# A change to a kernel

A Trainium2 kernel in raw Bass. Each change is traced through the code before it is run; then its result is given, and at the end why.

## The inputs

From the reference program:

~~~python
kernel_name = 'mk_gnn_ffn_d4_gnn_r16_d9afd5'
~~~

The reference program's inputs, by name, type and shape:

~~~text
x: float32 [625, 512]
src: int32 [20000]
dst: int32 [20000]
edge_type_32: int32 [20000]
edge_weight: float32 [20000]
edge_weight1: float32 [20000, 1]
L0_gnn_weight: float32 [8, 512, 512]
L0_gnn_bias: float32 [512]
L0_ffn_Wg: float32 [512, 16]
L0_ffn_bg: float32 [16]
L0_ffn_We: float32 [16, 512, 512]
L0_ffn_be: float32 [16, 512]
L1_gnn_W_conv: float32 [512, 128]
L1_gnn_b_conv: float32 [128]
L1_gnn_W_lin: float32 [128, 512]
L1_gnn_b_lin: float32 [512]
L1_ffn_gate_weight: float32 [1, 512, 8]
L1_ffn_experts: float32 [8, 512, 512]
L2_gnn_bases: float32 [8, 512, 512]
L2_gnn_w_comp: float32 [32, 8]
L2_gnn_h_bias: float32 [512]
L2_ffn_W_ih: float32 [4, 2048, 512]
L2_ffn_W_hh: float32 [4, 2048, 512]
L2_ffn_b_ih: float32 [4, 2048]
L2_ffn_b_hh: float32 [4, 2048]
L2_ffn_W_sel: float32 [4, 1536]
L2_ffn_b_sel: float32 [4]
L3_gnn_W1: float32 [512, 1024]
L3_gnn_att_src1: float32 [4, 256]
L3_gnn_att_dst1: float32 [4, 256]
L3_gnn_b1: float32 [1024]
L3_gnn_W2: float32 [1024, 1024]
L3_gnn_att_src2: float32 [4, 256]
L3_gnn_att_dst2: float32 [4, 256]
L3_gnn_b2: float32 [1024]
L3_gnn_fcW: float32 [1024, 512]
L3_gnn_fcb: float32 [512]
L3_ffn_r_w1: float32 [512, 128]
L3_ffn_r_b1: float32 [128]
L3_ffn_r_w2: float32 [128, 3]
L3_ffn_r_b2: float32 [3]
L3_ffn_wq0: float32 [512, 512]
L3_ffn_wk0: float32 [512, 512]
L3_ffn_wv0: float32 [512, 512]
L3_ffn_wo0: float32 [512, 512]
L3_ffn_wq1: float32 [512, 512]
L3_ffn_wk1: float32 [512, 256]
L3_ffn_wv1: float32 [512, 256]
L3_ffn_wo1: float32 [512, 512]
L3_ffn_wq2: float32 [512, 512]
L3_ffn_wk2: float32 [512, 64]
L3_ffn_wv2: float32 [512, 64]
L3_ffn_wo2: float32 [512, 512]
~~~

## The kernel

This version passes the check below. Parts that the changes do not touch are left out, as marked.

~~~python
from contextlib import ExitStack
import concourse.bass as bass
from concourse import mybir
from concourse.alu_op_type import AluOpType as ALU
F32 = mybir.dt.float32
F16 = mybir.dt.float16
BF16 = mybir.dt.bfloat16
U32 = mybir.dt.uint32
I32 = mybir.dt.int32
ACT = mybir.ActivationFunctionType
X_AXIS = mybir.AxisListType.X
RMAX = bass.bass_isa.ReduceOp.absmax
N = 625
D = 512
R = 125
NT = N // R
KC = D // 128
# ... lines 18 to 24 left out
def allocate(nc, ctx, I):
    B = Buffers()
    B.I = I
    def sb(name, shape, dt):
        return ctx.enter_context(nc.sbuf_tensor(name, shape, dt))
    def sem(name):
        return ctx.enter_context(nc.semaphore(name))
    B.x = sb("x", [R, NT, D], F32)
    B.xn_full = sb("xn", [128, NT * D], F32)
    B.xn = B.xn_full[0:R, :].rearrange("p (j d) -> p j d", j=NT)
    B.xnT = sb("xnT", [128, KC * N], F32)
    B.ident = sb("ident", [128, 128], F32)
    B.iota_h = sb("iota_h", [R, N], F16)
    B.iota_f = sb("iota_f", [R, N], F32)
    B.ones = sb("ones", [128, 128], F32)
    B.zero = sb("zero", [128, 512], BF16)
    B.srci = sb("srci", [R, ET], I32)
    B.w = sb("w", [R, ET], F32)
    B.srcf = sb("srcf", [R, ET], F32)
    B.dstf = sb("dstf", [R, ET], F32)
    B.cnt = sb("cnt", [R, NT, N], F32)
    B.wdeg = sb("wdeg", [R, NT], F32)
    B.stats = sb("ln_stats_sb", [R, NT, 6], F32)
    B.mv = sb("ln_mv", [R, NT, 2], F32)
    B.var = sb("ln_var_sb", [R, NT], F32)
    B.root = sb("ln_root", [R, NT], F32)
    B.rstd = sb("ln_rstd_sb", [R, NT], F32)
    B.bank = [ctx.enter_context(nc.psum_tensor(f"bank{i}", [128, 512], F32)) for i in range(8)]
    B.ln_stats, B.ln_aggr, B.ln_rstd, B.ln_norm, B.ln_turn, B.ln_xnT, B.ln_var, B.ln_sqrt = [
        sem(n) for n in ("ln_stats", "ln_aggr", "ln_rstd", "ln_norm", "ln_turn", "ln_xnT", "ln_var", "ln_sqrt")]
    B.ln_calls = 0
    return B
def load_constants(nc, B):
    I = B.I
    with ExitStack() as ctx:
        loaded = ctx.enter_context(nc.semaphore("const_loaded"))
        block = ctx.enter_context(nc.Block())
        @block.sync
        def _(sp):
            sp.dma_start(B.x[:], I["x"].rearrange("(j p) d -> p j d", p=R)).then_inc(loaded, 16)
            sp.dma_start(B.ident[:], I["c_ident"]).then_inc(loaded, 16)
            sp.wait_ge(loaded, 32)
        @block.vector
        def _(dve):
            nc.vector.memset(B.ones[:], 1.0)
            nc.vector.memset(B.zero[:], 0.0)
        @block.gpsimd
        def _(pool):
            nc.gpsimd.iota(B.iota_f[:], [[1, N]], base=0, channel_multiplier=0,
                           allow_small_or_imprecise_dtypes=True)
            nc.gpsimd.iota(B.iota_h[:], [[1, N]], base=0, channel_multiplier=0,
                           allow_small_or_imprecise_dtypes=True)
# ... lines 77 to 107 left out
        def _(pe):
            for j in range(NT):
                pe.wait_ge(B.ln_norm, base + j + 1)
                for c in range(KC):
                    t = nc.tensor.transpose(B.bank[j][:, c * R:(c + 1) * R],
                                            B.xn[:, j, c * 128:(c + 1) * 128], B.ident[0:R, 0:R])
                t.then_inc(B.ln_turn, 1)
        @block.scalar
        def _(act):
            act.wait_ge(B.ln_var, call + 1)
            nc.scalar.activation(B.root[:], B.var[:], ACT.Sqrt).then_inc(B.ln_sqrt, 1)
            for j in range(NT):
                act.wait_ge(B.ln_turn, base + j + 1)
                nc.scalar.copy(B.xnT[:].rearrange("p (c n) -> p c n", c=KC)[:, :, j * R:(j + 1) * R],
                               B.bank[j][:, 0:KC * R].rearrange("p (c n) -> p c n", c=KC)).then_inc(B.ln_xnT, 1)
def count_edges(nc, ctx, B):
    I = B.I
    def sb(name, shape, dt):
        return here.enter_context(nc.sbuf_tensor(name, shape, dt))
    def sem(name):
        return nc.alloc_semaphore(name)
    (loaded, cast, wsplit, hot_ready, hot_used, wcols, done) = [
        sem("cnt_" + n) for n in "loaded cast wsplit hot_ready hot_used wcols done".split()]
    evac = sem("cnt_evac")
    S = N + 3
    TAIL = S - 512
    with ExitStack() as here:
# ... lines 135 to 139 left out
        block = here.enter_context(nc.Block())
# ... lines 141 to 143 left out
        def _(sp):
            for dst, name in ((B.srci, "src"), (dsti, "dst"), (B.w, "edge_weight")):
                sp.dma_start(dst[:], I[name].rearrange("(p k) -> p k", p=R)).then_inc(loaded, 16)
        @block.vector
        def _(dve):
# ... lines 149 to 174 left out
            for m in range(NT):
                nc.vector.tensor_copy(B.cnt[:, m, 0:512], B.bank[m][0:R, :]).then_inc(evac, 1)
                nc.vector.tensor_copy(B.cnt[:, m, 512:N], tail(m)[:, 0:N - 512]).then_inc(evac, 1)
                nc.vector.tensor_reduce(B.wdeg[:, m:m + 1], tail(m)[:, N - 512:TAIL], X_AXIS, ALU.add).then_inc(evac, 1)
# ... lines 179 to 195 left out
def chebyshev(nc, ctx, B):
    I = B.I
    K = I["L0_gnn_weight"].shape[0]
    def sb(name, shape, dt):
        return here.enter_context(nc.sbuf_tensor(name, shape, dt))
    def sem(name):
        return nc.alloc_semaphore(name)
    (w_loaded0, w_loaded1, bias_loaded, deg_done, dinv_step, row_done, lap_step, xw_done, prod_done, b_ready,
     half_ready, w_used, fin, root_done, rsqrt_step) = [sem("cheb_" + n) for n in (
         "w_loaded0 w_loaded1 bias_loaded deg_done dinv_step row_done lap_step xw_done prod_done b_ready "
         "half_ready w_used fin root_done rsqrt_step").split()]
    w_loaded = (w_loaded0, w_loaded1)
    xnT = B.xnT[:].rearrange("p (c n) -> p c n", c=KC)
    with ExitStack() as here:
# ... lines 210 to 219 left out
        block = here.enter_context(nc.Block())
        @block.sync
        def _(sp):
            sp.dma_start(bias[:], I["L0_gnn_bias"].rearrange("(a d) -> a d", a=1)).then_inc(bias_loaded, 16)
            for i, k in enumerate(reversed(range(K))):
                if i >= 2:
                    sp.wait_ge(w_used, i - 1)
                sp.dma_start(wk[:, i % 2], I["L0_gnn_weight"][k].rearrange("(c p) n -> p c n", p=128)
                             ).then_inc(w_loaded[i % 2], 16)
# ... lines 229 to 276 left out
        def _(act):
            act.wait_ge(dinv_step, 3)
            nc.scalar.activation(root[:], deg[:], ACT.Sqrt).then_inc(root_done, 1)
        @block.tensor
        def _(pe):
# ... lines 282 to 293 left out
            for i, k in enumerate(reversed(range(K))):
                pe.wait_ge(w_loaded[i % 2], 16 * (i // 2 + 1))
# ... lines 296 to 322 left out
def route_expert(nc, ctx, B):
    I = B.I
    EX = I["L0_ffn_Wg"].shape[1]
    def sb(name, shape, dt):
        return here.enter_context(nc.sbuf_tensor(name, shape, dt))
    def sem(name):
        return nc.alloc_semaphore(name)
    (g_loaded, e_loaded, mean_ready, logit_done, top_step, exp_done, picked, gate_ready, gate_wide, gate_kept,
     prod_done) = [sem("route_" + n) for n in (
         "g_loaded e_loaded mean_ready logit_done top_step exp_done picked gate_ready gate_wide gate_kept "
         "prod_done").split()]
    xnT = B.xnT[:].rearrange("p (c n) -> p c n", c=KC)
    with ExitStack() as here:
# ... lines 336 to 338 left out
        be = sb("route_be", [1, D], F32)
# ... lines 340 to 351 left out
        block = here.enter_context(nc.Block())
        @block.sync
        def _(sp):
            sp.dma_start(wg[:], I["L0_ffn_Wg"].rearrange("(c p) e -> p c e", p=128)).then_inc(g_loaded, 16)
            sp.dma_start(bg[:], I["L0_ffn_bg"].rearrange("(a e) -> a e", a=1)).then_inc(g_loaded, 16)
            sp.wait_ge(picked, 1)
            e = sp.value_load(pick[0:1, 0:1], min_val=0, max_val=EX - 1)
            sp.dma_start(we[:], I["L0_ffn_We"].rearrange("e (c p) n -> p (e c) n", p=128)[:, bass.ds(e * KC, KC), :]
                         ).then_inc(e_loaded, 16)
            sp.dma_start(be[:], I["L0_ffn_be"][bass.ds(e, 1), :]).then_inc(e_loaded, 16)
        @block.vector
        def _(dve):
            nc.vector.tensor_reduce(total[:], xnT, X_AXIS, ALU.add).then_inc(top_step, 1)
# ... lines 365 to 386 left out
        def _(act):
            act.wait_ge(top_step, 4)
            nc.scalar.activation(score[:], logit[:], ACT.Exp, bias=neg_top[:], accum_out=total_e[:]
                                 ).then_inc(exp_done, 1)
        @block.tensor
        def _(pe):
# ... lines 393 to 403 left out
            for m in range(NT):
                o = B.bank[m][0:R, :]
                nc.tensor.matmul(o, B.ones[0:1, 0:R], be[:], start=True, stop=False)
                for c in range(KC):
                    last = nc.tensor.matmul(o, xnT[:, c, m * R:(m + 1) * R], we[:, c, :], start=False,
# ... lines 409 to 413 left out
def gcn(nc, ctx, B):
    I = B.I
    H = I["L1_gnn_W_conv"].shape[1]
    def sb(name, shape, dt):
        return here.enter_context(nc.sbuf_tensor(name, shape, dt))
    def sem(name):
        return nc.alloc_semaphore(name)
    (loaded, deg_step, root_done, rsqrt_step, h_done, h_scaled, h_stored, idx_kept, hot_ready,
     hot_used, agg_done, agg_kept, bias_ready, bias_done, out_done) = [sem("gcn_" + n) for n in (
         "loaded deg_step root_done rsqrt_step h_done h_scaled h_stored idx_kept hot_ready "
         "hot_used agg_done agg_kept bias_ready bias_done out_done").split()]
    gathered = [sem(f"gcn_gathered{i}") for i in range(SLOTS)]
    idx_ready = [sem(f"gcn_idx_ready{i}") for i in range(SLOTS // LOT)]
    h_dram = nc.dram_tensor("gcn_h_rows", (N, H), F32, kind="Internal").ap()
    xnT = B.xnT[:].rearrange("p (c n) -> p c n", c=KC)
    with ExitStack() as here:
        wc = sb("gcn_wc", [128, KC, H], F32)
        wl = sb("gcn_wl", [H, D], F32)
        bc = sb("gcn_bc", [H, 1], F32)
        bl = sb("gcn_bl", [1, D], F32)
# ... lines 434 to 444 left out
        block = here.enter_context(nc.Block())
        @block.sync
        def _(sp):
            sp.dma_start(wc[:], I["L1_gnn_W_conv"].rearrange("(c p) h -> p c h", p=128)).then_inc(loaded, 16)
            sp.dma_start(wl[:], I["L1_gnn_W_lin"]).then_inc(loaded, 16)
            sp.dma_start(bc[:], I["L1_gnn_b_conv"].rearrange("(h a) -> h a", a=1)).then_inc(loaded, 16)
            sp.dma_start(bl[:], I["L1_gnn_b_lin"].rearrange("(a d) -> a d", a=1)).then_inc(loaded, 16)
            sp.wait_ge(h_scaled, NT)
            sp.dma_start(h_dram.rearrange("(j p) h -> p j h", p=R), h[:]).then_inc(h_stored, 16)
        @block.gpsimd
        def _(pool):
            pool.wait_ge(h_stored, 16)
            with pool.Fori(1, ET // SLOTS + 1) as g:
                for i in range(SLOTS):
                    if i % LOT == 0:
                        pool.wait_ge(h_stored, 16)
# ... lines 461 to 466 left out
        def _(dve):
# ... lines 468 to 477 left out
            for m in range(NT):
                dve.wait_ge(h_done, m + 1)
# ... lines 480 to 511 left out
        def _(act):
            act.wait_ge(deg_step, 3)
            nc.scalar.activation(root[:], deg[:], ACT.Sqrt).then_inc(root_done, 1)
        @block.tensor
        def _(pe):
            pe.wait_ge(loaded, 64)
            for m in range(NT):
                for c in range(KC):
                    last = nc.tensor.matmul(B.bank[2 + m][0:R, 0:H], xnT[:, c, m * R:(m + 1) * R], wc[:, c, :],
                                            start=(c == 0), stop=(c == KC - 1))
                last.then_inc(h_done, 1)
# ... lines 523 to 549 left out
def choose_experts(nc, ctx, B):
    I = B.I
# ... lines 552 to 554 left out
    def sb(name, shape, dt):
        return here.enter_context(nc.sbuf_tensor(name, shape, dt))
    def sem(name):
        return nc.alloc_semaphore(name)
    (g_loaded, w_loaded0, w_loaded1, logit_done, step, sum_done, gates_ready, gatesT_done, pick_step, taken_ready,
     taken_done, prod_done, added) = [sem("choose_" + n) for n in (
         "g_loaded w_loaded0 w_loaded1 logit_done step sum_done gates_ready gatesT_done pick_step taken_ready "
         "taken_done prod_done added").split()]
    w_loaded = (w_loaded0, w_loaded1)
    xnT = B.xnT[:].rearrange("p (c n) -> p c n", c=KC)
    with ExitStack() as here:
        wg = sb("choose_wg", [128, KC, EX], F32)
        we = sb("choose_we", [128, 2, KC, D], F32)
# ... lines 568 to 579 left out
        block = here.enter_context(nc.Block())
        def over_n(ap):
            return ap.rearrange("p (a e) -> p a e", a=1).to_broadcast((R, NT, EX))
        def over_e(ap):
            return ap.rearrange("p (j a) -> p j a", a=1).to_broadcast((R, NT, EX))
        @block.sync
        def _(sp):
            sp.dma_start(wg[:], I["L1_ffn_gate_weight"].rearrange("a (c p) e -> p (a c) e", p=128)
                         ).then_inc(g_loaded, 16)
            for e in range(EX):
                if e >= 2:
                    sp.wait_ge(prod_done, NT * (e - 1))
                sp.dma_start(we[:, e % 2], I["L1_ffn_experts"][e].rearrange("(c p) n -> p c n", p=128)
                             ).then_inc(w_loaded[e % 2], 16)
        @block.vector
        def _(dve):
# ... lines 596 to 599 left out
            for it in range(SINKHORN_ITERS):
                dve.wait_ge(sum_done, it + 1)
                nc.vector.tensor_reduce(by_e[:], B.bank[6][0:R, 0:NT * EX].rearrange("p (j e) -> p e j", j=NT),
                                        X_AXIS, ALU.add).then_inc(step, 1)
# ... lines 604 to 608 left out
                nc.vector.tensor_reduce(by_n[:], gates[:], X_AXIS, ALU.add).then_inc(step, 1)
# ... lines 610 to 632 left out
            nc.vector.tensor_reduce(last_e[:], order[:], X_AXIS, ALU.max).then_inc(pick_step, 1)
# ... lines 634 to 650 left out
        def _(pe):
            pe.wait_ge(g_loaded, 16)
            for m in range(NT):
                for c in range(KC):
                    last = nc.tensor.matmul(B.bank[5][0:R, m * EX:(m + 1) * EX], xnT[:, c, m * R:(m + 1) * R],
# ... lines 656 to 660 left out
                                 gates[:].rearrange("p j e -> p (j e)"), start=True, stop=True
                                 ).then_inc(sum_done, 1)
            pe.wait_ge(gates_ready, SINKHORN_ITERS + 1)
            for m in range(NT):
                o = B.bank[0][0:EX, m * R:(m + 1) * R] if m < 4 else B.bank[1][0:EX, 0:R]
                last = nc.tensor.transpose(o, gates[:, m, :], B.ident[0:R, 0:R])
            last.then_inc(gatesT_done, 1)
            pe.wait_ge(taken_ready, 1)
            for m in range(NT):
                last = nc.tensor.transpose(B.bank[2][0:R, m * EX:(m + 1) * EX], taken[:, m * R:(m + 1) * R],
                                           B.ident[0:EX, 0:EX])
            last.then_inc(taken_done, 1)
            for e in range(EX):
                pe.wait_ge(w_loaded[e % 2], 16 * (e // 2 + 1))
                for m in range(NT):
                    i = e * NT + m
                    if i >= 8:
                        pe.wait_ge(added, i - 7)
                    elif i == 0:
                        pe.wait_ge(pick_step, 4 + 2 * ROUNDS)
                    for c in range(KC):
                        last = nc.tensor.matmul(B.bank[i % 8][0:R, :], xnT[:, c, m * R:(m + 1) * R],
                                                we[:, e % 2, c, :], start=(c == 0), stop=(c == KC - 1))
                    last.then_inc(prod_done, 1)
GROUP = 16
L2_BASES = 8
def relational(nc, ctx, B):
    with nc.sbuf_tensor("rel_largest", [128, L2_BASES + 2], F32) as largest:
# ... lines 689 to 694 stand in the diff
    NR = I["c_w_compT"].shape[1]
# ... lines 696 to 720 stand in the diff
        mix = sb("rel_mix", [128, GROUP, NR], F32)
        ho = sb("rel_h_sb", [128, 3, Q, D], F32)
# ... lines 723 to 836 stand in the diff
    NR = I["c_w_compT"].shape[1]
    NB = L2_BASES
    def sb(name, shape, dt):
        return here.enter_context(nc.sbuf_tensor(name, shape, dt))
    def sem(name):
        return nc.alloc_semaphore(name)
    (loaded, idx_step, max_step, max_all, scale_step, norm_ready, hi_ready, lo_ready, hot_ready, used, bias_done,
     done) = [sem("sum_" + n) for n in (
         "loaded idx_step max_step max_all scale_step norm_ready hi_ready lo_ready hot_ready used bias_done "
         "done").split()]
    gathered = [sem(f"sum_gathered{i}") for i in range(SLOTS)]
    idx_ready = [sem(f"sum_idx_ready{i}") for i in range(SLOTS // LOT)]
    with ExitStack() as here:
        et = sb("sum_et", [R, ET], I32)
        norm = sb("sum_norm", [R, ET], F32)
        bias = sb("sum_bias", [1, D], F32)
        idxf = sb("sum_idxf", [R, ET], F32)
        idx_all = sb("sum_idx_all", [R, ET + AHEAD * LOT], I32)
        idx = sb("sum_idx", [R, SLOTS], I32)
        rows = sb("sum_rows", [R, SLOTS, D], F32)
        parts = sb("sum_parts", [R, BUFS, 2, D], F16)
        hot = sb("sum_hot", [R, BUFS, N], F16)
        mx = sb("sum_mx", [128, 3], F32)
        mxa = sb("sum_mxa", [128, 3], F32)
        bound = sb("sum_bound", [128, 1], F32)
        expo = sb("sum_expo", [128, 1], I32)
        code = sb("sum_code", [128, 2], I32)
        bits = sb("sum_bits", [128, 2], I32)
        scale, inv = bits[0:R, 0:1].bitcast(F32), bits[0:R, 1:2].bitcast(F32)
        block = here.enter_context(nc.Block())
        @block.sync
        def _(sp):
            sp.dma_start(et[:], I["edge_type_32"].rearrange("(p k) -> p k", p=R)).then_inc(loaded, 16)
            sp.dma_start(norm[:], I["edge_weight1"].rearrange("(p k) a -> p (k a)", p=R)).then_inc(loaded, 16)
            sp.dma_start(bias[:], I["L2_gnn_h_bias"].rearrange("(a d) -> a d", a=1)).then_inc(loaded, 16)
        @block.gpsimd
        def _(pool):
            pool.wait_ge(max_step, 4)
            nc.gpsimd.partition_all_reduce(mxa[:], mx[:], 128, RMAX).then_inc(max_all, 1)
            with pool.Fori(1, ET // SLOTS + 1) as g:
                for i in range(SLOTS):
# ... lines 878 to 880 left out
                    nc.gpsimd.indirect_dma_start(
                        out=rows[:, i, :], out_offset=None, in_=B.rel_h,
# ... lines 883 to 885 left out
        def _(dve):
# ... lines 887 to 890 left out
            nc.vector.scalar_tensor_tensor(out=idxf[:], in0=B.srcf[:], scalar=float(NR), in1=idxf[:],
# ... lines 892 to 898 left out
            nc.vector.tensor_reduce(B.largest[0:R, NB + 1:NB + 2], norm[:], X_AXIS, ALU.max,
                                    apply_absolute_value=True).then_inc(max_step, 1)
            nc.vector.tensor_reduce(mx[:, 0:1], B.largest[:, 0:NB], X_AXIS, ALU.max).then_inc(max_step, 1)
            nc.vector.tensor_copy(mx[:, 1:2], B.largest[:, NB:NB + 1]).then_inc(max_step, 1)
            dve.wait_ge(max_step, 1)
            nc.vector.tensor_copy(mx[:, 2:3], B.largest[:, NB + 1:NB + 2]).then_inc(max_step, 1)
            dve.wait_ge(max_all, 1)
            nc.vector.scalar_tensor_tensor(out=bound[:], in0=mxa[:, 0:1], scalar=float(NB * D), in1=mxa[:, 1:2],
# ... lines 907 to 980 left out
GC = D // 128 * 4
# ... lines 982 to 995 left out
def lstm(nc, ctx, B):
    with ExitStack() as here:
        def sb(name, shape, dt):
            return here.enter_context(nc.sbuf_tensor("lstm_" + name, shape, dt))
        L = Buffers()
# ... lines 1001 to 1005 left out
        L.h = B.xnT
# ... lines 1007 to 1009 left out
def lstm_inputs(nc, ctx, B, L):
    I = B.I
    def sb(name, shape, dt):
        return here.enter_context(nc.sbuf_tensor("xg_" + name, shape, dt))
    def sem(name):
        return nc.alloc_semaphore("xg_" + name)
    (b_loaded, w_bias, bias_step, bias_stored, counts_kept, done, hi_ready, rest_ready, mid_ready, lo_ready, lx_done,
     lx_kept, lx_stored, max_step, max_all, scale_step, scale_ready, high_ready, low_ready) = [sem(n) for n in (
         "b_loaded w_bias bias_step bias_stored counts_kept done hi_ready rest_ready mid_ready lo_ready lx_done "
         "lx_kept lx_stored max_step max_all scale_step scale_ready high_ready low_ready").split()]
    w_loaded = [sem(f"w_loaded{i}") for i in range(2)]
    piece_loaded = [sem(f"piece_loaded{i}") for i in range(PIECES)]
    stored = [sem(f"stored{i}") for i in range(4)]
# ... lines 1023 to 1025 left out
    B.xg = nc.dram_tensor("lstm_xg", (GROUPS, STEPS, 3, 512), BF16, kind="Internal").ap()
    B.bias = nc.dram_tensor("lstm_bias", (GROUPS, 3, 512), BF16, kind="Internal").ap()
    B.lx = nc.dram_tensor("lstm_lx", (STEPS, CELLS), F32, kind="Internal").ap()
    B.cnt_kept = nc.dram_tensor("lstm_cnt", (R, NT, N), F32, kind="Internal").ap()
    xnT = B.xnT[:].rearrange("p (c n) -> p c n", c=KC)
# ... lines 1031 to 1036 left out
    split = L.raw[:].bitcast(F16).rearrange("p n (a k) -> p n a k", a=2)
    with ExitStack() as here:
# ... lines 1039 to 1049 left out
        block = here.enter_context(nc.Block())
        @block.sync
        def _(sp):
# ... lines 1053 to 1056 left out
            sp.dma_start(w[:, 0], I["c_w_ih"][0]).then_inc(w_loaded[0], 16)
            sp.dma_start(B.cnt_kept, B.cnt[:]).then_inc(counts_kept, 16)
            sp.dma_start(w[:, 1], I["c_w_ih"][1]).then_inc(w_loaded[1], 16)
# ... lines 1060 to 1064 left out
            for n in range(2, GROUPS):
                sp.wait_ge(done, NT * (n - 1))
                sp.dma_start(w[:, n % 2], I["c_w_ih"][n]).then_inc(w_loaded[n % 2], 16)
# ... lines 1068 to 1087 left out
        def _(dve):
# ... lines 1089 to 1098 left out
            def take_max(p):
                dve.wait_ge(piece_loaded[p], 16)
                nc.vector.tensor_reduce(mx[:, p:p + 1], L.raw[:, SHIFT + p * PER:SHIFT + (p + 1) * PER, :].rearrange(
                    "p n k -> p (n k)"), X_AXIS, ALU.max, apply_absolute_value=True).then_inc(max_step, 1)
# ... lines 1103 to 1116 left out
            def take_low(n):
                dve.wait_ge(high_ready, n + 1)
                nc.vector.scalar_tensor_tensor(out=split[:, n, 1, :], in0=L.raw[:, n + SHIFT, :], scalar=scale,
# ... lines 1120 to 1133 left out
            for i in range(TILES + 1):
# ... lines 1135 to 1138 left out
                if i == FIRST_MAX + 2 * PIECES:
                    dve.wait_ge(max_step, PIECES)
                    nc.vector.tensor_reduce(mx1[:], mx[:], X_AXIS, ALU.max).then_inc(max_step, 1)
# ... lines 1142 to 1152 left out
        def _(act):
            def keep_hi(i):
# ... lines 1155 to 1159 left out
                nc.scalar.copy(parts[:, i % 4, 0], B.bank[i % 6][0:R, :]).then_inc(hi_ready, 1)
            def keep_mid(i):
                act.wait_ge(rest_ready, i + 1)
                nc.scalar.copy(parts[:, i % 4, 1], rest[:, i % 2]).then_inc(mid_ready, 1)
# ... lines 1164 to 1179 left out
        def _(pe):
            for i in range(TILES):
                n, m = i // NT, i % NT
                if m == 0:
                    pe.wait_ge(w_loaded[n % 2], 16 * (n // 2 + 1))
# ... lines 1185 to 1198 left out
def lstm_steps(nc, ctx, B, L):
    I = B.I
    def sb(name, shape, dt):
        return here.enter_context(nc.sbuf_tensor("step_" + name, shape, dt))
    def sem(name):
        return nc.alloc_semaphore("step_" + name)
    (lx_loaded, counts_back, init, cleared, rows_loaded, rows_ready, bias_loaded, xg_loaded, injected, input_score_ready, score_done, top_ready, picked,
     done_f, done_g, done_i, done_o, summed_f, summed_g, summed_i, summed_o, sig_f, sig_i, tanh_g, sig_o, fc_ready,
     ig_ready, c_ready, tc_ready, h_weight_ready, h_ready, h_hi_ready, h_lo_ready, h_kept) = [sem(n) for n in (
# ... lines 1208 to 1218 left out
    with ExitStack() as here:
# ... lines 1220 to 1233 left out
        block = here.enter_context(nc.Block())
# ... lines 1235 to 1258 left out
        def _(pool):
            def keep(t, n):
                pool.wait_ge(h_ready, n)
                nc.gpsimd.tensor_copy(L.h[:, bass.ds(t * 4, 4)], state[:, 4:8]).then_inc(h_kept, 1)
            keep(0, 1)
            with pool.Fori(1, STEPS) as t:
                keep(t, t + 1)
        @block.scalar
        def _(act):
            def activate(n, ahead=True, last=False):
# ... lines 1269 to 1279 left out
                if ahead:
                    nc.scalar.copy(input_score[:], L.lx[:, bass.ds(n * CELLS, CELLS)]).then_inc(input_score_ready, 1)
# ... lines 1282 to 1362 left out
        def _(dve):
# ... lines 1364 to 1377 left out
            def weigh_h(n):
                dve.wait_ge(sig_o, n)
                nc.vector.tensor_tensor(h_weight[:], L.wsel[:, :, 4:8], act_out[:, 12:16].rearrange(
                    "p (a k) -> p a k", a=1).to_broadcast((128, CELLS, KC)), ALU.mult).then_inc(h_weight_ready, 1)
# ... lines 1382 to 1436 left out
def add_hidden(nc, ctx, B, L):
    turned = nc.alloc_semaphore("hidden_turned")
# ... lines 1439 to 1441 left out
        def _(pe):
            for m in range(NT):
                for c in range(KC):
                    last = nc.tensor.transpose(B.bank[m][0:R, c * 128:(c + 1) * 128], h[:, m * R:(m + 1) * R, c],
                                               B.ident[:])
                last.then_inc(turned, 1)
        @block.vector
        def _(dve):
            for m in range(NT):
                dve.wait_ge(turned, m + 1)
                for c in range(KC):
                    x = B.x[:, m, :].rearrange("p (q c r) -> p q c r", q=4, c=KC)[:, :, c, :]
                    nc.vector.scalar_tensor_tensor(
                        out=x, in0=B.bank[m][0:R, c * 128:(c + 1) * 128].rearrange("p (q r) -> p q r", q=4),
                        scalar=1.0 / H_SCALE, in1=x, op0=ALU.mult, op1=ALU.add)
# ... lines 1457 to 1459 left out
def graph_attention(nc, ctx, B):
    I = B.I
    with ExitStack() as here:
        def sb(name, shape, dt):
            return here.enter_context(nc.sbuf_tensor(name, shape, dt))
# ... lines 1465 to 1471 left out
        xnT = B.xnT[:].rearrange("p (c n) -> p c n", c=KC)
# ... lines 1473 to 1481 left out
        def _(sp):
            sp.dma_start(G.sel[:], B.I["c_sel4"].rearrange("h (a r) -> h a r", a=HEADS)).then_inc(loaded, 16)
            sp.wait_ge(loaded, 16)
        @block.vector
        def _(dve):
            for m in range(NT):
                d = B.cnt[:, m, m * R:(m + 1) * R]
                nc.vector.tensor_tensor(d, d, B.ident[0:R, 0:R], ALU.add).then_inc(looped, 1)
            for m in range(NT):
                dve.wait_ge(looped, m + 1)
                nc.vector.tensor_scalar(G.absent[:, m, :], B.cnt[:, m, :], 0.0, -BIG, ALU.is_equal, ALU.mult)
def gat_layer(nc, ctx, B, G, layer, inT, kc):
    I = B.I
    def sb(name, shape, dt):
        return here.enter_context(nc.sbuf_tensor(f"gat{layer}_" + name, shape, dt))
    def sem(name):
        return nc.alloc_semaphore(f"gat{layer}_" + name)
    (w_loaded, v_loaded, h_done, h_kept, step, a_ready, aT_done, aT_ready, row_done, e_ready, leaked, masked, top_ready,
     exp_ready, p_ready, p_turned, pT_kept_a, pT_kept_v, out_done, scaled, kept) = [sem(n) for n in (
         "w_loaded v_loaded h_done h_kept step a_ready aT_done aT_ready row_done e_ready leaked masked top_ready "
         "exp_ready p_ready p_turned pT_kept_a pT_kept_v out_done scaled kept").split()]
    with ExitStack() as here:
# ... lines 1504 to 1519 left out
        block = here.enter_context(nc.Block())
# ... lines 1521 to 1525 left out
        def _(sp):
            sp.dma_start(w[:], I[f"L3_gnn_W{layer}"].rearrange("(c p) n -> p c n", p=128)).then_inc(w_loaded, 16)
            for i, name in enumerate(("src", "dst")):
                sp.dma_start(att[:, i, :], I[f"L3_gnn_att_{name}{layer}"].rearrange("(a h) d -> a (h d)", a=1)
                             .to_broadcast((R, HH))).then_inc(v_loaded, 16)
            sp.dma_start(bias[:], I[f"L3_gnn_b{layer}"].rearrange("(a d) -> a d", a=1).to_broadcast((R, HH))
                         ).then_inc(v_loaded, 16)
        @block.tensor
        def _(pe):
            pe.wait_ge(w_loaded, 16)
            for m in range(NT):
                for half in range(2):
# ... lines 1538 to 1544 left out
                    last.then_inc(h_done, 1)
# ... lines 1546 to 1587 left out
        def _(act):
            for m in range(NT):
                for half in range(2):
                    i = 2 * m + half
                    act.wait_ge(h_done, i + 1)
                    nc.scalar.copy(G.h[:, m, half * 512:(half + 1) * 512], B.bank[i % 8][0:R, :]).then_inc(h_kept, 1)
# ... lines 1594 to 1631 left out
        def _(dve):
            dve.wait_ge(v_loaded, 48)
            for m in range(NT):
                dve.wait_ge(h_kept, 2 * m + 2)
                for i in range(2):
# ... lines 1637 to 1640 left out
                    nc.vector.tensor_reduce(a[:, i, m, :], prod[:, i, :].rearrange("p (h d) -> p h d", h=HEADS),
                                            X_AXIS, ALU.add).then_inc(a_ready, 1)
# ... lines 1643 to 1651 left out
            def row_max(i):
# ... lines 1653 to 1655 left out
                nc.vector.tensor_reduce(top[:, i % 2:i % 2 + 1], em[:, i % 2, :], X_AXIS, ALU.max).then_inc(top_ready, 1)
# ... lines 1657 to 1696 left out
        def _(pool):
            for i, (hd, m) in enumerate(TILES):
                pool.wait_ge(leaked, i + 1)
                if i >= 2:
                    pool.wait_ge(exp_ready, i - 1)
                nc.gpsimd.tensor_tensor(em[:, i % 2, :], leaky[:, i % 2, :], G.absent[:, m, :], ALU.add
                                        ).then_inc(masked, 1)
def gat_turn(nc, ctx, B, G, layer):
    turned, kept_a, kept_v = [nc.alloc_semaphore(f"gat_turn{layer}_{n}")
                              for n in ("turned", "kept_a", "kept_v")]
    C = HH // 128
    with nc.Block() as block:
        @block.tensor
        def _(pe):
            for c in range(C):
                if c >= 4:
                    pe.wait_ge(kept_a, c - 3)
                    pe.wait_ge(kept_v, c - 3)
# ... lines 1715 to 1720 left out
        def _(act):
            for c in range(C):
                act.wait_ge(turned, c + 1)
                nc.scalar.copy(G.outT[:, c, 0:500], B.bank[2 * (c % 4)][:, 0:500]).then_inc(kept_a, 1)
        @block.vector
        def _(dve):
            for c in range(C):
                dve.wait_ge(turned, c + 1)
                nc.vector.tensor_copy(G.outT[:, c, 500:N], B.bank[2 * (c % 4) + 1][:, 0:R]).then_inc(kept_v, 1)
def gat_head(nc, ctx, B, G):
    I = B.I
# ... lines 1732 to 1736 left out
        block = here.enter_context(nc.Block())
        @block.sync
        def _(sp):
            sp.dma_start(w[:], I["L3_gnn_fcW"].rearrange("(c p) n -> p c n", p=128)).then_inc(loaded, 16)
            sp.dma_start(bias[:], I["L3_gnn_fcb"].rearrange("(a d) -> a d", a=1)).then_inc(loaded, 16)
        @block.tensor
        def _(pe):
            pe.wait_ge(loaded, 32)
            for m in range(NT):
                nc.tensor.matmul(B.bank[m][0:R, :], B.ones[0:1, 0:R], bias[:], start=True, stop=False)
                for c in range(C):
                    last = nc.tensor.matmul(B.bank[m][0:R, :], G.outT[:, c, m * R:(m + 1) * R], w[:, c, :],
                                            start=False, stop=(c == C - 1))
                last.then_inc(done, 1)
        @block.vector
        def _(dve):
            for m in range(NT):
                dve.wait_ge(done, m + 1)
                nc.vector.tensor_tensor(B.x[:, m, :], B.x[:, m, :], B.bank[m][0:R, :], ALU.add)
# ... lines 1756 to 1758 left out
def routed_attention(nc, ctx, B):
    I = B.I
    NK = len(KV)
    def sb(name, shape, dt):
        return here.enter_context(nc.sbuf_tensor("att_" + name, shape, dt))
    def sem(name):
        return nc.alloc_semaphore("att_" + name)
# ... lines 1766 to 1771 left out
    STAGES = 3
    w_loaded = [sem(f"w_loaded{i}") for i in range(STAGES)]
    xnT = B.xnT[:].rearrange("p (c n) -> p c n", c=KC)
# ... lines 1775 to 1807 left out
        block = here.enter_context(nc.Block())
# ... lines 1809 to 2040 left out
        def _(sp):
            sp.dma_start(out.rearrange("(j p) d -> p j d", p=R), B.x[:]).then_inc(stored, 16)
            sp.wait_ge(stored, 16)
def program(nc, I, out):
    with ExitStack() as ctx:
        B = allocate(nc, ctx, I)
# ... lines 2047 to 2094 left out
~~~

## The check

Each version is built for the chip and then run in the instruction-level simulator with its race detector on. The run must end, and the outputs must be finite and agree with the reference within bounds. A version can fail by a data race, a semaphore race, a deadlock, NaN or inf, wrong values, a read of memory that it has not written, or a refusal by the build. The simulator fills memory that was never written with NaN and refuses most reads of bytes that still belong to an earlier tile.

## Change 1, to the kernel above

~~~diff
--- before.py
+++ after.py
@@ -689,6 +689,10 @@
         B.largest = largest
         relational_rows(nc, ctx, B)
         relational_sum(nc, ctx, B)
+def rows_of(m):
+    return min(128, N - 128 * m)
+def groups_of(m):
+    return range(8 * m, min(8 * m + 8, N // GROUP))
 def relational_rows(nc, ctx, B):
     I = B.I
     NB = I["L2_gnn_bases"].shape[0]
@@ -696,25 +700,32 @@
     NG = N // GROUP
     QN = 128 // NR
     Q = GROUP // QN
+    LAST = NT - 1
+    BANKS = 8
     def sb(name, shape, dt):
         return here.enter_context(nc.sbuf_tensor(name, shape, dt))
     def sem(name):
         return nc.alloc_semaphore(name)
-    (w_loaded0, w_loaded1, comp_loaded, mix_ready, z_done, z_kept_a, z_kept_v, z_loaded, h_done, h_kept_a,
-     h_kept_v, last_kept, last_stored, base_looked) = [sem("rel_" + n) for n in (
-         "w_loaded0 w_loaded1 comp_loaded mix_ready z_done z_kept_a z_kept_v z_loaded h_done h_kept_a "
-         "h_kept_v last_kept last_stored base_looked").split()]
-    w_loaded = (w_loaded0, w_loaded1)
-    z_stored = [sem(f"rel_z_stored{i}") for i in range(2)]
+    (comp_loaded, mix_ready, filled, kept_v, kept_a, z_loaded, last_stored, base_looked) = [sem("rel_" + n) for n in (
+        "comp_loaded mix_ready filled kept_v kept_a z_loaded last_stored base_looked").split()]
+    w_loaded = [sem(f"rel_w_loaded{b}") for b in range(NB)]
+    z_stored = [sem(f"rel_z_stored{i}") for i in range(4)]
     h_stored = [sem(f"rel_h_stored{i}") for i in range(3)]
-    z_dram = nc.dram_tensor("rel_z", (NB, N, D), F32, kind="Internal").ap()
+    z_dram = nc.dram_tensor("rel_z", (NG + 1, NB, GROUP, D), F32, kind="Internal").ap()
     B.rel_h = nc.dram_tensor("rel_h", (N * NR, D), F32, kind="Internal").ap()
     xnT = B.xnT[:].rearrange("p (c n) -> p c n", c=KC)
+    def z_turn(m, b):
+        return b if m == 0 else NB + (m - 1) * (NB + 8 * Q) + b
+    def h_turn(g, q):
+        m = g // 8
+        return (NB + m * (NB + 8 * Q) + (NB if m < LAST else 0)) + (g % 8) * Q + q
+    LAST_TURN = h_turn(NG - 1, Q - 1) + 1
     with ExitStack() as here:
-        wb = sb("rel_bases", [128, 2, KC, D], F32)
-        z = sb("rel_z_sb", [R, 2, NT, D], F32)
-        zg = sb("rel_zg", [128, NG, D], F32)
+        wb = sb("rel_bases", [128, NB, KC, D], F32)
+        z = sb("rel_z_sb", [128, 4, D], F32)
+        zg = sb("rel_zg", [128, 2, 8, D], F32)
         z_last = sb("rel_z_last", [NB, D], F32)
+        h_last = sb("rel_h_last", [NR, D], F32)
         compT = sb("rel_compT", [NB, NR], F32)
         comp_rep = sb("rel_comp_rep", [128, NR], F32)
         same = sb("rel_same", [128, GROUP], F32)
@@ -723,114 +734,156 @@
         block = here.enter_context(nc.Block())
         @block.sync
         def _(sp):
+            def z_rows(m, b):
+                j = z_turn(m, b)
+                sp.wait_ge(kept_a if j % 2 else kept_v, j // 2 + 1)
+                full = len(groups_of(m)) * GROUP
+                sp.dma_start(z_dram[8 * m:8 * m + len(groups_of(m)), b], z[0:full, b % 4, :]
+                             ).then_inc(z_stored[b % 4], 16)
+                if m == LAST:
+                    sp.dma_start(z_dram[NG, b, 0:1, :], z[full:full + 1, b % 4, :]).then_inc(z_stored[b % 4], 16)
+            def z_groups(m):
+                k = len(groups_of(m))
+                for i in range(4):
+                    sp.wait_ge(z_stored[i], 16 * (NB // 4) * (m + 1 + (1 if m == LAST else 0)))
+                sp.dma_start(zg[:, m % 2, 0:k, :], z_dram[8 * m:8 * m + k].rearrange("g b i d -> (b i) g d")
+                             ).then_inc(z_loaded, 16)
+                if m == LAST:
+                    sp.dma_start(z_last[:], z_dram[NG, :, 0, :]).then_inc(z_loaded, 16)
+            def h_rows(g):
+                sp.wait_ge(kept_v, h_turn(g, Q - 2) // 2 + 1)
+                sp.wait_ge(kept_a, h_turn(g, Q - 1) // 2 + 1)
+                sp.dma_start(B.rel_h[g * GROUP * NR:(g + 1) * GROUP * NR, :].rearrange("(q p) d -> p q d", p=128),
+                             ho[:, g % 3]).then_inc(h_stored[g % 3], 16)
+            sp.dma_start(wb[:, 0], I["L2_gnn_bases"][0].rearrange("(c p) n -> p c n", p=128)).then_inc(w_loaded[0], 16)
+            sp.dma_start(wb[:, 1], I["L2_gnn_bases"][1].rearrange("(c p) n -> p c n", p=128)).then_inc(w_loaded[1], 16)
             sp.dma_start(same[:], I["c_same16"]).then_inc(comp_loaded, 16)
             sp.dma_start(compT[:], I["c_w_compT"]).then_inc(comp_loaded, 16)
+            for b in range(2, NB):
+                sp.dma_start(wb[:, b], I["L2_gnn_bases"][b].rearrange("(c p) n -> p c n", p=128)
+                             ).then_inc(w_loaded[b], 16)
             for b in range(NB):
                 sp.dma_start(comp_rep[b * GROUP:(b + 1) * GROUP, :],
                              I["c_w_compT"][b:b + 1, :].to_broadcast((GROUP, NR))).then_inc(comp_loaded, 16)
-            for b in range(NB):
-                if b >= 2:
-                    sp.wait_ge(z_done, NT * (b - 1))
-                    sp.wait_ge(base_looked, b)
-                sp.dma_start(wb[:, b % 2], I["L2_gnn_bases"][b].rearrange("(c p) n -> p c n", p=128)
-                             ).then_inc(w_loaded[b % 2], 16)
-            for g in range(NG):
-                i = g % 3
-                sp.wait_ge(h_kept_a, g + 1)
-                sp.wait_ge(h_kept_v, g + 1)
-                sp.dma_start(B.rel_h[g * GROUP * NR:(g + 1) * GROUP * NR, :].rearrange("(q p) d -> p q d", p=128),
-                             ho[:, i]).then_inc(h_stored[i], 16)
-            sp.wait_ge(last_kept, 1)
-            sp.dma_start(B.rel_h[NG * GROUP * NR:N * NR, :], z[0:NR, 0, 0, :]).then_inc(last_stored, 16)
+            for m in range(NT):
+                for b in range(NB):
+                    z_rows(m, b)
+                z_groups(m)
+                if m >= 1:
+                    for g in groups_of(m - 1):
+                        h_rows(g)
+            for g in groups_of(LAST):
+                h_rows(g)
+            sp.wait_ge(kept_v if LAST_TURN % 2 == 0 else kept_a, LAST_TURN // 2 + 1)
+            sp.dma_start(B.rel_h[NG * GROUP * NR:N * NR, :], h_last[:]).then_inc(last_stored, 16)
             sp.wait_ge(last_stored, 16)
             for i in range(3):
                 sp.wait_ge(h_stored[i], 16 * ((NG - 1 - i) // 3 + 1))
-        @block.gpsimd
-        def _(pool):
-            for b in range(NB):
-                pool.wait_ge(z_kept_a, 2 * (b + 1))
-                pool.wait_ge(z_kept_v, 3 * (b + 1))
-                pool.dma_start(z_dram[b].rearrange("(j p) d -> p j d", p=R), z[:, b % 2]).then_inc(z_stored[b % 2], 16)
-                pool.wait_ge(z_stored[b % 2], 16 * (b // 2 + 1))
-                pool.dma_start(zg[b * GROUP:(b + 1) * GROUP, :, :],
-                               z_dram[b, 0:NG * GROUP, :].rearrange("(g n) d -> n g d", n=GROUP)
-                               ).then_inc(z_loaded, 16)
-            pool.dma_start(z_last[:], z_dram[:, NG * GROUP, :]).then_inc(z_loaded, 16)
+        def z_free(eng, m, b):
+            j = NB * m + b
+            if j >= 4:
+                twice = 1 if j - 4 >= NB * LAST else 0
+                eng.wait_ge(z_stored[b % 4], 16 * (j // 4 + twice))
         @block.vector
         def _(dve):
-            nc.vector.memset(B.largest[:], 0.0).then_inc(base_looked, 1)
-            dve.wait_ge(comp_loaded, 16 * (2 + NB))
-            dve.wait_ge(base_looked, 1)
-            nc.vector.tensor_reduce(B.largest[:, NB:NB + 1], comp_rep[:], X_AXIS, ALU.max, apply_absolute_value=True)
-            nc.vector.tensor_tensor(mix[:], same[:].rearrange("p (i a) -> p i a", a=1).to_broadcast((128, GROUP, NR)),
-                                    comp_rep[:].rearrange("p (a r) -> p a r", a=1).to_broadcast((128, GROUP, NR)),
-                                    ALU.mult).then_inc(mix_ready, 1)
-            for b in range(NB):
-                dve.wait_ge(w_loaded[b % 2], 16 * (b // 2 + 1))
-                nc.vector.tensor_reduce(B.largest[:, b:b + 1], wb[:, b % 2].rearrange("p c n -> p (c n)"), X_AXIS,
-                                        ALU.max, apply_absolute_value=True).then_inc(base_looked, 1)
-                if b >= 2:
-                    dve.wait_ge(z_stored[b % 2], 16 * (b // 2))
-                for m in range(0, NT, 2):
-                    dve.wait_ge(z_done, NT * b + m + 1)
-                    nc.vector.tensor_copy(z[:, b % 2, m, :], B.bank[(NT * b + m) % 8][0:R, :]).then_inc(z_kept_v, 1)
-            for g in range(NG):
+            def keep_z(m, b):
+                j = z_turn(m, b)
+                z_free(dve, m, b)
+                dve.wait_ge(filled, j + 1)
+                nc.vector.tensor_copy(z[0:rows_of(m), b % 4, :], B.bank[j % BANKS][0:rows_of(m), :]
+                                      ).then_inc(kept_v, 1)
+            def keep_h(g, q):
+                j = h_turn(g, q)
                 if g >= 3:
                     dve.wait_ge(h_stored[g % 3], 16 * (g // 3))
-                dve.wait_ge(h_done, 2 * g + 1)
-                for q in (0, 1):
-                    last = nc.vector.tensor_copy(ho[:, g % 3, q, :], B.bank[(g % 2) * Q + q][:])
-                last.then_inc(h_kept_v, 1)
-            dve.wait_ge(h_done, 2 * NG + 1)
-            nc.vector.tensor_copy(z[0:NR, 0, 0, :], B.bank[(NG % 2) * Q][0:NR, :]).then_inc(last_kept, 1)
+                dve.wait_ge(filled, j + 1)
+                nc.vector.tensor_copy(ho[:, g % 3, q, :], B.bank[j % BANKS][:]).then_inc(kept_v, 1)
+            def look(b):
+                dve.wait_ge(w_loaded[b], 16)
+                nc.vector.tensor_reduce(B.largest[:, b:b + 1], wb[:, b].rearrange("p c n -> p (c n)"), X_AXIS,
+                                        ALU.max, apply_absolute_value=True)
+            nc.vector.memset(B.largest[:], 0.0).then_inc(base_looked, 1)
+            dve.wait_ge(base_looked, 1)
+            for m in range(NT):
+                for b in range(0, NB, 2):
+                    keep_z(m, b)
+                    if m == 0:
+                        look(b)
+                        look(b + 1)
+                if m == 0:
+                    dve.wait_ge(comp_loaded, 16 * (2 + NB))
+                    nc.vector.tensor_reduce(B.largest[:, NB:NB + 1], comp_rep[:], X_AXIS, ALU.max,
+                                            apply_absolute_value=True)
+                    nc.vector.tensor_tensor(
+                        mix[:], same[:].rearrange("p (i a) -> p i a", a=1).to_broadcast((128, GROUP, NR)),
+                        comp_rep[:].rearrange("p (a r) -> p a r", a=1).to_broadcast((128, GROUP, NR)),
+                        ALU.mult).then_inc(mix_ready, 1)
+                if m >= 1:
+                    for g in groups_of(m - 1):
+                        for q in range(0, Q, 2):
+                            keep_h(g, q)
+            for g in groups_of(LAST):
+                for q in range(0, Q, 2):
+                    keep_h(g, q)
+            dve.wait_ge(filled, LAST_TURN + 1)
+            nc.vector.tensor_copy(h_last[:], B.bank[LAST_TURN % BANKS][0:NR, :]).then_inc(kept_v, 1)
         @block.scalar
         def _(act):
-            for b in range(NB):
-                if b >= 2:
-                    act.wait_ge(z_stored[b % 2], 16 * (b // 2))
-                for m in range(1, NT, 2):
-                    act.wait_ge(z_done, NT * b + m + 1)
-                    nc.scalar.copy(z[:, b % 2, m, :], B.bank[(NT * b + m) % 8][0:R, :]).then_inc(z_kept_a, 1)
-            for g in range(NG):
+            def keep_z(m, b):
+                j = z_turn(m, b)
+                z_free(act, m, b)
+                act.wait_ge(filled, j + 1)
+                nc.scalar.copy(z[0:rows_of(m), b % 4, :], B.bank[j % BANKS][0:rows_of(m), :]).then_inc(kept_a, 1)
+            def keep_h(g, q):
+                j = h_turn(g, q)
                 if g >= 3:
                     act.wait_ge(h_stored[g % 3], 16 * (g // 3))
-                act.wait_ge(h_done, 2 * g + 2)
-                for q in (2, 3):
-                    last = nc.scalar.copy(ho[:, g % 3, q, :], B.bank[(g % 2) * Q + q][:])
-                last.then_inc(h_kept_a, 1)
+                act.wait_ge(filled, j + 1)
+                nc.scalar.copy(ho[:, g % 3, q, :], B.bank[j % BANKS][:]).then_inc(kept_a, 1)
+            for m in range(NT):
+                for b in range(1, NB, 2):
+                    keep_z(m, b)
+                if m >= 1:
+                    for g in groups_of(m - 1):
+                        for q in range(1, Q, 2):
+                            keep_h(g, q)
+            for g in groups_of(LAST):
+                for q in range(1, Q, 2):
+                    keep_h(g, q)
         @block.tensor
         def _(pe):
-            for b in range(NB):
-                pe.wait_ge(w_loaded[b % 2], 16 * (b // 2 + 1))
-                for m in range(NT):
-                    i = NT * b + m
-                    if i >= 8:
-                        pb, pm = (i - 8) // NT, (i - 8) % NT
-                        if pm % 2:
-                            pe.wait_ge(z_kept_a, 2 * pb + pm // 2 + 1)
-                        else:
-                            pe.wait_ge(z_kept_v, 3 * pb + pm // 2 + 1)
+            def bank_free(j):
+                if j >= BANKS:
+                    pe.wait_ge(kept_a if j % 2 else kept_v, (j - BANKS) // 2 + 1)
+            def multiply(m):
+                for b in range(NB):
+                    j = z_turn(m, b)
+                    if m == 0:
+                        pe.wait_ge(w_loaded[b], 16)
+                    bank_free(j)
                     for c in range(KC):
-                        last = nc.tensor.matmul(B.bank[i % 8][0:R, :], xnT[:, c, m * R:(m + 1) * R],
-                                                wb[:, b % 2, c, :], start=(c == 0), stop=(c == KC - 1))
-                    last.then_inc(z_done, 1)
-            pe.wait_ge(mix_ready, 1)
-            pe.wait_ge(z_kept_a, 2 * NB)
-            pe.wait_ge(z_kept_v, 3 * NB)
-            pe.wait_ge(z_loaded, 16 * (NB + 1))
-            for g in range(NG):
-                if g >= 2:
-                    pe.wait_ge(h_kept_v, g - 1)
-                    pe.wait_ge(h_kept_a, g - 1)
-                for q in range(Q):
-                    last = nc.tensor.matmul(B.bank[(g % 2) * Q + q][:],
-                                            mix[:, q * QN:(q + 1) * QN, :].rearrange("p i r -> p (i r)"),
-                                            zg[:, g, :], start=True, stop=True)
-                    if q % 2:
-                        last.then_inc(h_done, 1)
-            pe.wait_ge(h_kept_v, NG - 1)
-            nc.tensor.matmul(B.bank[(NG % 2) * Q][0:NR, :], compT[:], z_last[:], start=True, stop=True
-                             ).then_inc(h_done, 1)
+                        last = nc.tensor.matmul(B.bank[j % BANKS][0:rows_of(m), :],
+                                                xnT[:, c, 128 * m:128 * m + rows_of(m)], wb[:, b, c, :],
+                                                start=(c == 0), stop=(c == KC - 1))
+                    last.then_inc(filled, 1)
+            def combine(m):
+                pe.wait_ge(mix_ready, 1)
+                pe.wait_ge(z_loaded, 16 * (m + 1 + (1 if m == LAST else 0)))
+                for g in groups_of(m):
+                    for q in range(Q):
+                        j = h_turn(g, q)
+                        bank_free(j)
+                        nc.tensor.matmul(B.bank[j % BANKS][:],
+                                         mix[:, q * QN:(q + 1) * QN, :].rearrange("p i r -> p (i r)"),
+                                         zg[:, m % 2, g % 8, :], start=True, stop=True).then_inc(filled, 1)
+            multiply(0)
+            for m in range(1, NT):
+                multiply(m)
+                combine(m - 1)
+            combine(LAST)
+            bank_free(LAST_TURN)
+            nc.tensor.matmul(B.bank[LAST_TURN % BANKS][0:NR, :], compT[:], z_last[:], start=True, stop=True
+                             ).then_inc(filled, 1)
 BUFS = 4
 def relational_sum(nc, ctx, B):
     I = B.I
~~~

### Trace

1. The hunks, in the diff's order.
- Helpers `rows_of(m)` and `groups_of(m)`: tiles of 128 rows, eight groups of 16 rows each.
- Setup: semaphores become `filled`, `kept_v`, `kept_a`, `z_loaded`, `w_loaded[0..7]`, `z_stored[0..3]`. `z_dram` is now (NG+1, NB, 16, D). `z_turn`, `h_turn` and `LAST_TURN` number the PSUM uses. `wb` has NB slots, `z` four, `zg` two, and `h_last` is new.
- SP: `z_rows`, `z_groups` and `h_rows` take over the `z`, `zg`, `z_last` and `ho` DMAs, and the gpsimd block is removed.
- DVE and ACT: even turns go to DVE, odd turns to ACT, through `keep_z` and `keep_h`; `look` fills `B.largest`.
- PE: `multiply`, `combine` and `bank_free`, with `combine(m-1)` after `multiply(m)`.

2. Shapes. N = 625, NT = 5, NB = 8, NG = 39. The removed code copied q in (0, 1) and (2, 3), so Q = 4, QN = 4, NR = 32. `rows_of` gives 128 four times, then 113. `groups_of(4)` is 32..38, so `full` = 112 and tile row 112 is global row 624. The `xnT` slice ends at 512 + 113 = 625. All rows are covered once.

3. Do the turn numbers match PE's order? `multiply(0)` is 0..7 and `multiply(1)` is 8..15. `h_turn(0,0)` = 8+0+8 = 16, so `combine(0)` is 16..47. `z_turn(2,0)` = 48, and `combine(1)` is 56..87. `z_turn(4,0)` = 128, and `combine(3)` is 136..167. For m = 4, `h_turn(32,0)` = 8+160 = 168, and `h_turn(38,3)` = 195. `LAST_TURN` = 196. They match, with no gaps.

4. Are the banks guarded? Each base is even, so parity equals that of b or q. DVE's count after even turn j is j/2+1, and ACT's after odd j is j//2+1. `bank_free(8)` waits for `kept_v` 1, which is turn 0; `bank_free(196)` waits for `kept_v` 95, which is turn 188. Each copy waits for `filled` j+1, and the Trainium skill (TensorE page) has matmuls complete in program order. Writers and readers of a bank are ordered. The final `kept_v` wait, 99, equals the 99 even turns in 0..196.

5. Are the four `z` slots guarded? `z_free` for (0,4) waits for `z_stored[0]` 16, the one store so far. For (1,0), j = 8 and the wait is 32, meaning both m = 0 stores. For (4,0), j = 32 and the wait is 128: eight stores. For (4,4), j = 36 and the wait is 160: nine stores plus the tail DMA of (4,0). Each wait is for everything issued on that semaphore, and the next store depends on the copy behind the wait. `z_groups(4)` waits for 32*6 = 192, which equals ten full stores and two tail stores. These close.

6. Layouts. `z_dram[8m:8m+k]` as `"g b i d -> (b i) g d"` has strides 16*D for b and D for i, so (b i) merges to 128 partitions. That agrees with partition b*16+i of `comp_rep` and `mix`. The store has destination [8,16,512] and source [128,512], with equal element count and order; whether the builder accepts unequal ranks is not shown by any printed line, and no finding rests on it.

7. Can `z_groups(2)` overwrite `zg[:, 0]` while `combine(0)` reads it? SP first passes `z_rows(2,7)`, turn 55, so `filled` was at least 56, and turns 16..47 are complete. The same holds at m = 3 (turn 95 against 87) and m = 4 (135 against 127). Reuse of the slots is ordered.

8. Is the arrival of a group load told apart from the next one? `zg` now has two slots and a single semaphore for all its loads: `zg[:, m % 2, 0:k, :] ... .then_inc(z_loaded, 16)`, and PE does `pe.wait_ge(z_loaded, 16 * (m + 1 + ...))`. Trip m = 0: SP issues load 0 into `zg[:,0]`. It then runs `z_rows(1, b)` for all b, waiting only on `kept_v`/`kept_a` for turns 8..15, and `z_groups(1)`, which waits only on `z_stored[i]` at 64. No SP wait names `z_loaded`.

9. Could something indirect hold load 1 until load 0 lands? Turns 8..15 are `multiply(1)`, which PE issues before `combine(0)` and so before its first `z_loaded` wait. Their copies need `z_free` (stores into DRAM), `filled` and bank space from turns 0..7. DVE also waits for `comp_loaded` and `w_loaded`. None depends on `z_loaded`. The `h_rows` calls that would need `combine(0)` come after `z_groups(1)`. Load 1 can therefore be issued with load 0 still in flight.

10. What then meets `pe.wait_ge(z_loaded, 16)`? The Trainium skill (DMA page) says a DMA's 16 is made of separate engine completions, that DMAs on one queue are not ordered in completion, and that two in flight sharing one semaphore can fill each other's count. So a few +1s of load 1 can stand in for missing ones of load 0. `combine(0)` would then read `zg[:, 0, g % 8, :]` unfinished. The wait can be met by different increments.

11. Is it confined to m = 0? For m = 1 the wait is 32. `z_groups(2)` needs only turns 48..55, issued before `combine(1)`. Load 1 is not known complete then, so loads 1 and 2 overlap in the same way. The same holds at m = 2 and m = 3. At m = 4 the wait is 96, the total of all six DMAs, and only that one is sound.

12. The removed code waited once for the total, `16 * (NB + 1)`, before any read of `zg`. That total had no ambiguity. The partial counts are new.

13. Remaining places. `h_stored[g % 3]` waits for 16*(g//3), all stores so far on that slot, and `h_rows` waits for turns q = 2 and q = 3, which cover the earlier turns on each engine. `w_loaded[b]` has one DMA each, and `comp_loaded` waits for its full 160. `base_looked` orders the memset before `look`. Progress: load 0 depends on turns 0..7 only, `mix_ready` on the m = 0 trip only, and `h_rows(0)` on turns 18 and 19 after `combine(0)` starts, so no cycle is seen.

14. Space. Per partition, `wb` goes 16 to 64 KiB, `z` 20 to 8, `zg` 78 to 32, and `h_last` adds 2, so the sum falls.

15. Weighing. The arithmetic, banks, slots and final values hold. The fault is `z_loaded`, shared by overlapping loads and waited at intermediate multiples of 16, first at `combine(0)`. The unordered `zg` read follows from the same ambiguous wait, so a semaphore race is the forecast, ahead of a data race report. The missing order holds whatever the DMA timing.

Verdict before the run: it fails with a semaphore race (chance of passing: 7 in 100).

### Result

The version failed with a semaphore race.

~~~text
SemaphoreRace: SP (I-2604) increments semaphore 114:rel_z_loaded from 16 to 32 and is not ordered after PE (I-3483)'s wait for it >= 16, which can be met by SP (I-2583) (incremented it to 16) and also by this update: on hardware the wait may pass after either.
~~~

## Trying a fix

Step 10 found this fault: I-2583 is load 0 and I-2604 load 1, both on rel_z_loaded, while combine(0)'s wait at I-3483 asks for 16. Two semaphores by the parity of m separate loads in flight; same-parity loads are already ordered by step 7's chain.

~~~diff
--- before.py
+++ after.py
@@ -707,6 +707,7 @@
     def sem(name):
         return nc.alloc_semaphore(name)
-    (comp_loaded, mix_ready, filled, kept_v, kept_a, z_loaded, last_stored, base_looked) = [sem("rel_" + n) for n in (
-        "comp_loaded mix_ready filled kept_v kept_a z_loaded last_stored base_looked").split()]
+    (comp_loaded, mix_ready, filled, kept_v, kept_a, last_stored, base_looked) = [sem("rel_" + n) for n in (
+        "comp_loaded mix_ready filled kept_v kept_a last_stored base_looked").split()]
+    z_loaded = [sem(f"rel_z_loaded{i}") for i in range(2)]
     w_loaded = [sem(f"rel_w_loaded{b}") for b in range(NB)]
     z_stored = [sem(f"rel_z_stored{i}") for i in range(4)]
@@ -748,7 +749,7 @@
                     sp.wait_ge(z_stored[i], 16 * (NB // 4) * (m + 1 + (1 if m == LAST else 0)))
                 sp.dma_start(zg[:, m % 2, 0:k, :], z_dram[8 * m:8 * m + k].rearrange("g b i d -> (b i) g d")
-                             ).then_inc(z_loaded, 16)
+                             ).then_inc(z_loaded[m % 2], 16)
                 if m == LAST:
-                    sp.dma_start(z_last[:], z_dram[NG, :, 0, :]).then_inc(z_loaded, 16)
+                    sp.dma_start(z_last[:], z_dram[NG, :, 0, :]).then_inc(z_loaded[m % 2], 16)
             def h_rows(g):
                 sp.wait_ge(kept_v, h_turn(g, Q - 2) // 2 + 1)
@@ -869,5 +870,5 @@
             def combine(m):
                 pe.wait_ge(mix_ready, 1)
-                pe.wait_ge(z_loaded, 16 * (m + 1 + (1 if m == LAST else 0)))
+                pe.wait_ge(z_loaded[m % 2], 16 * (m // 2 + 1 + (1 if m == LAST else 0)))
                 for g in groups_of(m):
                     for q in range(Q):
~~~

Loads 0, 2 and 4 count on one semaphore, loads 1 and 3 on the other. SP issues load m+2 only after turns that PE runs behind combine(m)'s wait. The last wait is 64, the total of loads 0, 2, 4 and z_last. One more semaphore is allocated, from the 256 on the core, of which some are reserved. A second fault could still show past this point, but the other counts close in the recount. Chance of passing: 88 in 100.

The patched version passed the check.

The run confirms in the simulator that one semaphore per parity of m is enough; the patched version was not run on a chip. It cures the fault: a load's increment can no longer stand in for another's at a wait in `combine`. It adds no wait, so loads m and m+1 may still overlap, and it gives up one more semaphore. The recounted waits show no other place to mend.

## Why change 1 failed

The rule that decides the case lies behind the message: a DMA's increment that a wait did not count has to be ordered after that wait, or after the increments that it counted. The Trainium skill's DMA page gives the reason, since a 16 is made of separate engine completions. On a chip `combine(0)` could read unfinished `zg[:, 0]`, so harm is possible (not run).

Before the change PE waited once for the whole total, `16 * (NB + 1)`, ahead of any read of `zg`.

The trace in hindsight. Steps 8 to 10 decided it, and they hold. Recounted, these agree: turns 16..47 for `combine(0)`, `LAST_TURN` 196, waits of 128, 160 and 192 on `z_stored`, 96 for six loads, 160 on `comp_loaded`. The unordered `zg` read named in step 15 is the same fault. Step 6 left open the [8,16,512] store from [128,512]; the patched version keeps that line, so the build accepts it. Its pass also supports, in the simulator, the bank, slot and progress findings of steps 4, 5, 7 and 13.

Step 7's chain does more than guard `zg`: turn 55 follows `combine(0)`'s wait on PE, so load 2 is ordered after that wait. That is why two semaphores suffice for five group loads.

To carry over. When a set of loads with a single total wait is turned into a pipeline of loads with partial waits, check for each partial DMA wait whether the next load on that semaphore is ordered after the wait, or after the increments that the wait counts. If it is ordered after neither, give each load that may be in flight its own semaphore, wait only for the full total, or have the issuing engine wait for the earlier load before it issues the next.
